# Rework of the last chunk's schedule: branch-major adjacency products for the final half, and the closing layers divided between ScalarE and VectorE by column tile

A Trainium2 kernel in raw Bass, reviewed for correctness before it was run.

## The reference

~~~python
import numpy as np
import jax
import jax.numpy as jnp
def _softmax(x, axis=-1):
    return jax.nn.softmax(x, axis=axis)
def _gelu(x):
    return jax.nn.gelu(x, approximate=True)
def _silu(x):
    return jax.nn.silu(x)
def _sigmoid(x):
    return jax.nn.sigmoid(x)
def _layernorm(x, axis=-1, eps=1e-05):
    m = jnp.mean(x, axis=axis, keepdims=True)
    v = jnp.var(x, axis=axis, keepdims=True)
    return (x - m) / jnp.sqrt(v + eps)
def _scatter_add(tgt, idx, src, axis=0):
    return tgt.at[idx].add(src)
def _segment_sum(src, seg, n):
    return jax.ops.segment_sum(src, seg, n)
kernel_name = 'mk_adj_resnorm_d1_adj_r2_ec4b5b'
def setup_inputs(seed: int=0):
    np.random.seed(seed)
    _w = jnp.asarray
    def _rec_inputs():
        import jax
        import jax.numpy as jnp
        _gk = jax.random.key(seed)
        x = -0.0005207 + 1.001 * jax.random.normal(jax.random.fold_in(_gk, 1), (4096, 128), jnp.float32)
        _a = jax.random.bernoulli(jax.random.fold_in(_gk, 2), 0.00195312, (4096, 4096))
        _a = jnp.logical_or(_a, jnp.swapaxes(_a, -1, -2))
        _a = jnp.logical_or(_a, jnp.eye(4096, dtype=bool))
        _af = _a.astype(jnp.float32)
        _af = _af * jax.random.uniform(jax.random.fold_in(_gk, 3), (4096, 4096), jnp.float32, 0.05, 1)
        adj = _af
        return (x, adj)
    x, adj = _rec_inputs()
    def _L0_gnn_setup():
        import jax, jax.numpy as jnp
        import numpy as np
        N = 4096
        D = 128
        L = 3
        def _cxin_conv(x, a, eps, W, b):
            ax = a @ x
            h = ax + (1.0 + eps[0]) * ax
            for i in range(L):
                h = jax.nn.relu(h @ W[i].T + b[i])
            return h
        key = jax.random.key(seed)
        ks = jax.random.split(key, 8)
        s = 1.0 / np.sqrt(D)
        return {'x1': jax.random.normal(ks[0], (N, D), jnp.float32), 'x2': jax.random.normal(ks[1], (N, D), jnp.float32), 'G1': jax.random.uniform(ks[2], (N, N), jnp.float32), 'G2': jax.random.uniform(ks[3], (N, N), jnp.float32), 'eps1': jnp.zeros((1,), jnp.float32), 'eps2': jnp.zeros((1,), jnp.float32), 'W1': jax.random.normal(ks[4], (L, D, D), jnp.float32) * s, 'b1': jnp.zeros((L, D), jnp.float32), 'W2': jax.random.normal(ks[5], (L, D, D), jnp.float32) * s, 'b2': jnp.zeros((L, D), jnp.float32), 'Wm': jax.random.normal(ks[6], (D, 2 * D), jnp.float32) * (1.0 / np.sqrt(2 * D)), 'bm': jnp.zeros((D,), jnp.float32)}
    _L0_gnn_all = _L0_gnn_setup()
    _L0_gnn_in = {k: v for k, v in _L0_gnn_all.items() if k in ('x2', 'eps1', 'eps2', 'W1', 'b1', 'W2', 'b2', 'Wm', 'bm')}
    del _L0_gnn_all
    return {'x': x, 'adj': adj, 'L0_gnn_x2': _L0_gnn_in['x2'], 'L0_gnn_eps1': _L0_gnn_in['eps1'], 'L0_gnn_eps2': _L0_gnn_in['eps2'], 'L0_gnn_W1': _L0_gnn_in['W1'], 'L0_gnn_b1': _L0_gnn_in['b1'], 'L0_gnn_W2': _L0_gnn_in['W2'], 'L0_gnn_b2': _L0_gnn_in['b2'], 'L0_gnn_Wm': _L0_gnn_in['Wm'], 'L0_gnn_bm': _L0_gnn_in['bm']}
def reference(x, adj, L0_gnn_x2, L0_gnn_eps1, L0_gnn_eps2, L0_gnn_W1, L0_gnn_b1, L0_gnn_W2, L0_gnn_b2, L0_gnn_Wm, L0_gnn_bm):
    import jax
    import jax.numpy as jnp
    def _L0_gnn_ref(x1, x2, G1, G2, eps1, eps2, W1, b1, W2, b2, Wm, bm):
        import jax, jax.numpy as jnp
        import numpy as np
        N = 4096
        D = 128
        L = 3
        def _cxin_conv(x, a, eps, W, b):
            ax = a @ x
            h = ax + (1.0 + eps[0]) * ax
            for i in range(L):
                h = jax.nn.relu(h @ W[i].T + b[i])
            return h
        out1 = _cxin_conv(x1, G1, eps1, W1, b1)
        out2 = _cxin_conv(x2, G2, eps2, W2, b2)
        merged = jnp.concatenate((out1, out2), axis=1)
        return merged @ Wm.T + bm
    x = _layernorm(x + _L0_gnn_ref(x, L0_gnn_x2, adj, adj, L0_gnn_eps1, L0_gnn_eps2, L0_gnn_W1, L0_gnn_b1, L0_gnn_W2, L0_gnn_b2, L0_gnn_Wm, L0_gnn_bm), axis=-1)
    return x
_drawn_inputs = setup_inputs
def setup_inputs(seed=0):
    import zlib
    import numpy as np
    out = dict(_drawn_inputs(seed))
    spreads = {'L0_gnn_b1': (0.0, 0.1), 'L0_gnn_b2': (0.0, 0.1), 'L0_gnn_bm': (0.0, 0.1)}
    factors = {}
    for name, (base, spread) in spreads.items():
        noise = np.random.default_rng([zlib.crc32(name.encode()), seed]).standard_normal(out[name].shape)
        drawn = base * np.exp(spread * noise) if base else spread * noise
        out[name] = jnp.asarray(drawn.astype(out[name].dtype))
    for name, factor in factors.items():
        out[name] = (out[name] * factor).astype(out[name].dtype)
    return out
~~~

## The kernel before

This version passed the check below.

~~~python
import concourse.bass as bass
from concourse import mybir
from contextlib import ExitStack
P = 128
def graph_layer_kernel(nc, xs, adj, eps, w1, b1, w2, b2, wm, bm, out):
    F32, F32R, BF16 = mybir.dt.float32, mybir.dt.float32r, mybir.dt.bfloat16
    ALU, ACT = mybir.AluOpType, mybir.ActivationFunctionType
    CHUNKS, GROUPS, _, _ = adj.shape
    _, N, D = xs.shape
    TILES = N // P
    GK = TILES // GROUPS
    CT = TILES // CHUNKS
    CW = CT * P
    HT = CT // 2
    HW = HT * P
    LAYERS = w1.shape[1]
    RAW, SPLIT = 4, 8
    LAST = CHUNKS - 1
    EPS = 1e-5
    WARM = 9
    out_tiles = out.rearrange("(p t) d -> p t d", p=P)
    out_chunks = out.rearrange("(p c t) d -> c p t d", p=P, t=CT)
    x_tiles = xs.rearrange("b (p t) d -> p b t d", p=P)
    ctx = ExitStack()
    with ctx:
        def sb(name, shape, dt=F32):
            return ctx.enter_context(nc.sbuf_tensor(name, shape, dt))
        def pb(name, shape):
            return ctx.enter_context(nc.psum_tensor(name, shape, F32))
        def sem(name):
            return ctx.enter_context(nc.semaphore(name))
        a_raw = sb("a_raw", [P, RAW, GK * CW])
        a_hi = sb("a_hi", [P, SPLIT, GK * CW], F32R)
        a_lo = sb("a_lo", [P, SPLIT, GK * CW], F32R)
        x_raw = sb("x_raw", [P, 2, TILES, D])
        x_hi = sb("x_hi", [P, 2, TILES, D], F32R)
        x_lo = sb("x_lo", [P, 2, TILES, D], F32R)
        w_raw = sb("w_raw", [P, 2 * LAYERS + 2, D])
        w_hi = sb("w_hi", [P, 2 * LAYERS, D], F32R)
        w_lo = sb("w_lo", [P, 2 * LAYERS, D], F32R)
        wm_parts = sb("wm_parts", [P, 2, 2, D], F32R)
        bias = sb("bias", [P, 2, LAYERS])
        eps_in = sb("eps_in", [P, 2])
        two_eps = sb("two_eps", [P, 2])
        bm_all = sb("bm_all", [P, D])
        var_eps = sb("var_eps", [P, 1])
        table_warm = sb("table_warm", [P, 1])
        pe_warm = sb("pe_warm", [P, CW], BF16)
        h = sb("h", [P, 2, CW])
        h_hi = sb("h_hi", [P, 2, CW], F32R)
        h_lo = sb("h_lo", [P, 2, CW], F32R)
        y = sb("y", [P, CT, D])
        y_out = sb("y_out", [P, CT, D])
        stats = sb("stats", [P, CT, 6])
        mean_var = sb("mean_var", [P, CT, 2])
        std = sb("std", [P, CT])
        rstd = sb("rstd", [P, CT])
        ps_ax = [pb(f"ps_ax{b}", [P, CW]) for b in range(2)]
        ps_z = [pb(f"ps_z{b}", [P, CW]) for b in range(2)]
        ps_m = pb("ps_m", [P, CT, 2, D])
        ps_ax_end = [pb(f"ps_ax_end{b}", [P, CW]) for b in range(2)]
        ps_m_end = ps_ax[0]
        x_landed = [sem(f"x_landed{g}") for g in range(GROUPS)]
        tile_landed = [sem(f"tile_landed{s}") for s in range(RAW * GK)]
        raw_landed = [sem(f"raw_landed{s}") for s in range(RAW)]
        w_landed = sem("w_landed")
        small_landed = sem("small_landed")
        bm_landed = sem("bm_landed")
        stored = sem("stored")
        last_stored = sem("last_stored")
        x_hi_ready = sem("x_hi_ready")
        x_lo_ready = sem("x_lo_ready")
        x_res_ready = sem("x_res_ready")
        w_hi_ready = sem("w_hi_ready")
        w_lo_ready = sem("w_lo_ready")
        const_ready = sem("const_ready")
        two_eps_ready = sem("two_eps_ready")
        pe_warm_ready = sem("pe_warm_ready")
        hi_ready = sem("hi_ready")
        lo_ready = sem("lo_ready")
        group_used = sem("group_used")
        ax_done = sem("ax_done")
        z_done = sem("z_done")
        h_ready = sem("h_ready")
        h_hi_ready = sem("h_hi_ready")
        h_lo_ready = sem("h_lo_ready")
        m_done = sem("m_done")
        y_hi_done = sem("y_hi_done")
        y_ready = sem("y_ready")
        stats_done = sem("stats_done")
        var_done = sem("var_done")
        std_done = sem("std_done")
        rstd_done = sem("rstd_done")
        y_out_ready = sem("y_out_ready")
        end_h_ready = [sem(f"end_h_ready{b}") for b in range(2)]
        end_z_done = [sem(f"end_z_done{b}") for b in range(2)]
        def split_count(c, g):
            return c * GROUPS + (TILES - GROUPS + g + 1)
        block = ctx.enter_context(nc.Block())
        @block.sync
        def _(sp):
            for g in range(GROUPS):
                tiles = slice(g * GK, (g + 1) * GK)
                sp.dma_start(x_raw[:, :, tiles, :], x_tiles[:, :, tiles, :]).then_inc(x_landed[g], 16)
                if g >= RAW:
                    sp.wait_ge(lo_ready, (g - RAW + 1) * GK)
                for k in range(GK):
                    sp.dma_start(a_raw[:, g % RAW, k * CW:(k + 1) * CW],
                                 adj[0, g, :, k * CW:(k + 1) * CW]).then_inc(tile_landed[g % RAW * GK + k], 16)
            with sp.Fori(1, LAST) as c:
                for g in range(GROUPS):
                    sp.wait_ge(lo_ready, split_count(c, g - RAW))
                    sp.dma_start(a_raw[:, g % RAW], adj[bass.ds(c, 1), g].rearrange("o p n -> p (o n)")).then_inc(raw_landed[g % RAW], 16)
            for g in range(GROUPS):
                sp.wait_ge(lo_ready, split_count(LAST, g - RAW))
                sp.dma_start(a_raw[:, g % RAW], adj[LAST, g]).then_inc(raw_landed[g % RAW], 16)
            for half in range(2):
                sp.wait_ge(y_out_ready, LAST + half + 1)
                tiles = slice(half * HT, (half + 1) * HT)
                sp.dma_start(out_chunks[LAST, :, tiles, :], y_out[:, tiles, :]).then_inc(last_stored, 16)
            sp.wait_ge(stored, 16 * LAST)
            sp.wait_ge(last_stored, 32)
        @block.gpsimd
        def _(pool):
            pool.wait_ge(x_hi_ready, 2)
            pool.dma_start(w_raw[:, 0:LAYERS], w1).then_inc(w_landed, 16)
            pool.dma_start(w_raw[:, LAYERS:2 * LAYERS], w2).then_inc(w_landed, 16)
            pool.dma_start(w_raw[:, 2 * LAYERS:], wm).then_inc(w_landed, 16)
            pool.dma_start(bias[:, 0], b1).then_inc(small_landed, 16)
            pool.dma_start(bias[:, 1], b2).then_inc(small_landed, 16)
            pool.dma_start(eps_in[:], eps[None, :].broadcast_to([P, 2])).then_inc(small_landed, 16)
            pool.dma_start(bm_all[:], bm[None, :].broadcast_to([P, D])).then_inc(bm_landed, 16)
            pool.wait_ge(bm_landed, 16)
            for c in range(CHUNKS):
                pool.wait_ge(x_lo_ready, (c + 1) * CT // GK)
                rows = x_raw[:, 0, c * CT:(c + 1) * CT, :]
                nc.gpsimd.tensor_tensor(rows, rows, bm_all[:, None, :].broadcast_to([P, CT, D]),
                                        ALU.add).then_inc(x_res_ready, 1)
            with pool.Fori(0, LAST) as c:
                pool.wait_ge(y_out_ready, c + 1)
                pool.dma_start(out_chunks[bass.ds(c, 1)].rearrange("o p t d -> p (o t d)"),
                               y_out[:].rearrange("p t d -> p (t d)")).then_inc(stored, 16)
        @block.scalar
        def _(act):
            def split_hi(c, g):
                act.wait_ge(raw_landed[g % RAW], (c * (GROUPS // RAW) + (g // RAW + 1 - GROUPS // RAW)) * 16)
                act.wait_ge(group_used, c * GROUPS + (g - SPLIT + 1))
                nc.scalar.activation(a_hi[:, g % SPLIT], a_raw[:, g % RAW], ACT.Copy).then_inc(hi_ready, 1)
            def ax_hi(s, last_group, w):
                for b in range(2):
                    if b == 0:
                        act.wait_ge(ax_done, s + 1)
                    else:
                        act.wait_ge(group_used, last_group)
                    nc.scalar.activation(h_hi[:, b, 0:w], ps_ax[b][:, 0:w], ACT.Copy,
                                         scale=two_eps[:, b:b + 1]).then_inc(h_hi_ready, 1)
            def relu(s, l, w):
                for b in range(2):
                    act.wait_ge(z_done, s * (2 * LAYERS) + (2 * l + b + 1))
                    nc.scalar.activation(h[:, b, 0:w], ps_z[b][:, 0:w], ACT.Relu,
                                         bias=bias[:, b, l:l + 1]).then_inc(h_ready, 1)
            def std_dev(s, tiles):
                act.wait_ge(var_done, s + 1)
                nc.scalar.activation(std[:, tiles], mean_var[:, tiles, 1], ACT.Sqrt,
                                     bias=var_eps[:]).then_inc(std_done, 1)
            act.wait_ge(const_ready, 1)
            nc.scalar.activation(table_warm[:], var_eps[:], ACT.Sqrt)
            for g in range(GROUPS):
                tiles = slice(g * GK, (g + 1) * GK)
                act.wait_ge(x_landed[g], 16)
                nc.scalar.activation(x_hi[:, :, tiles, :], x_raw[:, :, tiles, :], ACT.Copy).then_inc(x_hi_ready, 1)
                for k in range(GK):
                    act.wait_ge(tile_landed[g % RAW * GK + k], (g // RAW + 1) * 16)
                    if g >= SPLIT and k == 0:
                        act.wait_ge(group_used, g - SPLIT + 1)
                    cols = slice(k * CW, (k + 1) * CW)
                    nc.scalar.activation(a_hi[:, g % SPLIT, cols], a_raw[:, g % RAW, cols],
                                         ACT.Copy).then_inc(hi_ready, 1)
                if g == GROUPS - 2:
                    act.wait_ge(w_landed, 48)
                    nc.scalar.activation(w_hi[:], w_raw[:, 0:2 * LAYERS], ACT.Copy)
                    nc.scalar.activation(wm_parts[:, :, 0, :], w_raw[:, 2 * LAYERS:], ACT.Copy).then_inc(w_hi_ready, 1)
                    act.wait_ge(small_landed, 48)
                    act.wait_ge(two_eps_ready, 1)
            with act.Fori(1, LAST) as c:
                split_hi(c, 0)
                split_hi(c, 1)
                ax_hi(c - 1, c * GROUPS, CW)
                for l in range(LAYERS):
                    split_hi(c, 2 * l + 2)
                    split_hi(c, 2 * l + 3)
                    relu(c - 1, l, CW)
                for g in range(2 * LAYERS + 2, 2 * LAYERS + 7):
                    split_hi(c, g)
                std_dev(c - 1, slice(0, CT))
                for g in range(2 * LAYERS + 7, GROUPS):
                    split_hi(c, g)
            for half, (s, w) in enumerate(((LAST - 1, CW), (LAST, HW))):
                g = half * (GROUPS // 2)
                split_hi(LAST, g)
                split_hi(LAST, g + 1)
                if half == 1:
                    act.wait_ge(m_done, LAST)
                ax_hi(s, LAST * GROUPS + g, w)
                for l in range(LAYERS):
                    split_hi(LAST, g + 2 * l + 2)
                    split_hi(LAST, g + 2 * l + 3)
                    if half == 1 and l == 0:
                        std_dev(LAST - 1, slice(0, CT))
                    relu(s, l, w)
            act.wait_ge(ax_done, LAST + 2)
            nc.scalar.activation(h[:, 0, HW:], ps_ax_end[0][:, 0:HW], ACT.Copy,
                                 scale=two_eps[:, 0:1]).then_inc(end_h_ready[0], 1)
            std_dev(LAST, slice(0, HT))
            for l in range(LAYERS):
                act.wait_ge(end_z_done[0], l + 1)
                nc.scalar.activation(h[:, 0, HW:], ps_z[0][:, HW:], ACT.Relu,
                                     bias=bias[:, 0, l:l + 1]).then_inc(end_h_ready[0], 1)
            std_dev(LAST + 1, slice(HT, CT))
        @block.vector
        def _(dve):
            def split_lo(c, g):
                dve.wait_ge(hi_ready, split_count(c, g))
                nc.vector.tensor_tensor(a_lo[:, g % SPLIT], a_raw[:, g % RAW], a_hi[:, g % SPLIT].bitcast(F32),
                                        ALU.subtract).then_inc(lo_ready, 1)
            def ax_lo(s, w):
                for b in range(2):
                    dve.wait_ge(h_hi_ready, s * (2 * LAYERS + 2) + (b + 1))
                    nc.vector.scalar_tensor_tensor(out=h_lo[:, b, 0:w], in0=ps_ax[b][:, 0:w],
                                                   scalar=two_eps[:, b:b + 1], in1=h_hi[:, b, 0:w].bitcast(F32),
                                                   op0=ALU.mult, op1=ALU.subtract).then_inc(h_lo_ready, 1)
            def split_h(s, l, w):
                for b in range(2):
                    n = 2 * l + b + 1
                    dve.wait_ge(h_ready, s * (2 * LAYERS) + n)
                    nc.vector.tensor_copy(h_hi[:, b, 0:w], h[:, b, 0:w]).then_inc(h_hi_ready, 1)
                    dve.wait_ge(h_hi_ready, s * (2 * LAYERS + 2) + (2 + n))
                    nc.vector.tensor_tensor(h_lo[:, b, 0:w], h[:, b, 0:w], h_hi[:, b, 0:w].bitcast(F32),
                                            ALU.subtract).then_inc(h_lo_ready, 1)
            def norm_sum(s, rows, tiles):
                dve.wait_ge(m_done, s + 1)
                nc.vector.tensor_tensor(y[:, tiles, :], ps_m[:, tiles, 0, :], rows, ALU.add).then_inc(y_hi_done, 1)
                dve.wait_ge(y_hi_done, s + 1)
                nc.vector.tensor_tensor(y[:, tiles, :], ps_m[:, tiles, 1, :], y[:, tiles, :], ALU.add).then_inc(y_ready, 1)
            def norm_stats(s, tiles):
                dve.wait_ge(y_ready, s + 1)
                for t in range(tiles.start, tiles.stop):
                    last = nc.vector.bn_stats(stats[:, t, :], y[:, t, :])
                last.then_inc(stats_done, 1)
            def norm_var(tiles):
                for t in range(tiles.start, tiles.stop):
                    last = nc.vector.bn_aggr(mean_var[:, t, :], stats[:, t, :])
                last.then_inc(var_done, 1)
            def norm_apply(s, tiles):
                dve.wait_ge(std_done, s + 1)
                nc.vector.reciprocal(rstd[:, tiles], std[:, tiles]).then_inc(rstd_done, 1)
                dve.wait_ge(rstd_done, s + 1)
                for t in range(tiles.start, tiles.stop):
                    last = nc.vector.tensor_scalar(y_out[:, t, :], y[:, t, :], mean_var[:, t, 0:1], rstd[:, t:t + 1],
                                                   ALU.subtract, ALU.mult)
                last.then_inc(y_out_ready, 1)
            ALL, HALF, OTHER_HALF = slice(0, CT), slice(0, HT), slice(HT, CT)
            nc.vector.memset(pe_warm[:], 0.0).then_inc(pe_warm_ready, 1)
            nc.vector.memset(var_eps[:], EPS).then_inc(const_ready, 1)
            for g in range(GROUPS):
                tiles = slice(g * GK, (g + 1) * GK)
                dve.wait_ge(x_hi_ready, g + 1)
                nc.vector.tensor_tensor(x_lo[:, :, tiles, :], x_raw[:, :, tiles, :], x_hi[:, :, tiles, :].bitcast(F32),
                                        ALU.subtract).then_inc(x_lo_ready, 1)
                for k in range(GK):
                    dve.wait_ge(hi_ready, g * GK + k + 1)
                    cols = slice(k * CW, (k + 1) * CW)
                    nc.vector.tensor_tensor(a_lo[:, g % SPLIT, cols], a_raw[:, g % RAW, cols],
                                            a_hi[:, g % SPLIT, cols].bitcast(F32), ALU.subtract).then_inc(lo_ready, 1)
                if g == GROUPS - 2:
                    dve.wait_ge(w_hi_ready, 1)
                    nc.vector.tensor_tensor(w_lo[:], w_raw[:, 0:2 * LAYERS], w_hi[:].bitcast(F32), ALU.subtract)
                    nc.vector.tensor_tensor(wm_parts[:, :, 1, :], w_raw[:, 2 * LAYERS:],
                                            wm_parts[:, :, 0, :].bitcast(F32), ALU.subtract).then_inc(w_lo_ready, 1)
                if g == GROUPS - 3:
                    dve.wait_ge(small_landed, 48)
                    nc.vector.tensor_scalar(two_eps[:], eps_in[:], 1.0, 1.0, ALU.add, ALU.add).then_inc(two_eps_ready, 1)
            dve.wait_ge(two_eps_ready, 1)
            dve.wait_ge(x_res_ready, CHUNKS)
            with dve.Fori(1, LAST) as c:
                split_lo(c, 0)
                split_lo(c, 1)
                ax_lo(c - 1, CW)
                for l in range(LAYERS):
                    split_lo(c, 2 * l + 2)
                    split_lo(c, 2 * l + 3)
                    split_h(c - 1, l, CW)
                for g in range(2 * LAYERS + 2, 2 * LAYERS + 5):
                    split_lo(c, g)
                norm_sum(c - 1, x_raw[:, 0, bass.ds((c - 1) * CT, CT), :], ALL)
                norm_stats(c - 1, ALL)
                dve.wait_ge(stats_done, c)
                split_lo(c, 2 * LAYERS + 5)
                norm_var(ALL)
                split_lo(c, 2 * LAYERS + 6)
                norm_apply(c - 1, ALL)
                for g in range(2 * LAYERS + 7, GROUPS - 1):
                    split_lo(c, g)
                dve.wait_ge(stored, c * 16)
                split_lo(c, GROUPS - 1)
            for half, (s, w) in enumerate(((LAST - 1, CW), (LAST, HW))):
                g = half * (GROUPS // 2)
                split_lo(LAST, g)
                split_lo(LAST, g + 1)
                ax_lo(s, w)
                for l in range(LAYERS):
                    split_lo(LAST, g + 2 * l + 2)
                    split_lo(LAST, g + 2 * l + 3)
                    if half == 1 and l == 0:
                        norm_sum(LAST - 1, x_raw[:, 0, (LAST - 1) * CT:LAST * CT, :], ALL)
                        norm_stats(LAST - 1, ALL)
                        dve.wait_ge(stats_done, LAST)
                        norm_var(ALL)
                    split_h(s, l, w)
                    if half == 1 and l == 0:
                        norm_apply(LAST - 1, ALL)
            norm_sum(LAST, x_raw[:, 0, LAST * CT:LAST * CT + HT, :], HALF)
            norm_stats(LAST, HALF)
            dve.wait_ge(stats_done, LAST + 1)
            norm_var(HALF)
            dve.wait_ge(group_used, CHUNKS * GROUPS)
            nc.vector.tensor_scalar(h[:, 1, HW:], ps_ax_end[1][:, 0:HW], two_eps[:, 1:2], None,
                                    ALU.mult).then_inc(end_h_ready[1], 1)
            dve.wait_ge(stored, LAST * 16)
            norm_apply(LAST, HALF)
            for l in range(LAYERS):
                dve.wait_ge(end_z_done[1], l + 1)
                nc.vector.tensor_scalar(h[:, 1, HW:], ps_z[1][:, HW:], bias[:, 1, l:l + 1], 0.0,
                                        ALU.add, ALU.max).then_inc(end_h_ready[1], 1)
            dve.wait_ge(m_done, LAST + 2)
            nc.vector.tensor_tensor(y[:, OTHER_HALF, :], ps_m_end[:, 0:HW].rearrange("p (t d) -> p t d", d=D),
                                    x_raw[:, 0, LAST * CT + HT:, :], ALU.add).then_inc(y_ready, 1)
            norm_stats(LAST + 1, OTHER_HALF)
            dve.wait_ge(stats_done, LAST + 2)
            norm_var(OTHER_HALF)
            norm_apply(LAST + 1, OTHER_HALF)
        @block.tensor
        def _(pe):
            def matmul3(dst, w_parts, m_parts, start, stop):
                (wh, wl), (mh, ml) = w_parts, m_parts
                nc.tensor.matmul(dst, wh, mh, start=start, stop=False)
                nc.tensor.matmul(dst, wl, mh, start=False, stop=False)
                return nc.tensor.matmul(dst, wh, ml, start=False, stop=stop)
            def adj_branch(ps, b, g, t0, tiles, w):
                for k in range(tiles):
                    t = t0 + k
                    cols = slice(k * w, (k + 1) * w)
                    last = matmul3(ps[b][:, 0:w], (x_hi[:, b, t, :], x_lo[:, b, t, :]),
                                   (a_hi[:, g % SPLIT, cols], a_lo[:, g % SPLIT, cols]), t == 0, t == TILES - 1)
                return last
            def adj_pair(c, l, between=None):
                halves = isinstance(c, int) and c == LAST
                tiles, w = (2 * GK, HW) if halves else (GK, CW)
                in_half = GROUPS // 2 if halves else GROUPS
                ps = ps_ax_end if halves and 2 * l >= in_half else ps_ax
                for b in range(2):
                    if l == 0:
                        pe.wait_ge(h_lo_ready, (c - 1) * (2 * LAYERS + 2) + (b + 1))
                    for g in (2 * l, 2 * l + 1):
                        if b == 0:
                            pe.wait_ge(lo_ready, split_count(c, g))
                        last = adj_branch(ps, b, g, g % in_half * tiles, tiles, w)
                        if b == 1:
                            last.then_inc(group_used, 1)
                        elif g % in_half == in_half - 1:
                            last.then_inc(ax_done, 1)
                    if b == 0 and between:
                        between()
            def layer(s, l, w):
                for b in range(2):
                    pe.wait_ge(h_lo_ready, s * (2 * LAYERS + 2) + (2 * l + b + 1))
                    i = b * LAYERS + l
                    matmul3(ps_z[b][:, 0:w], (w_hi[:, i, :], w_lo[:, i, :]), (h_hi[:, b, 0:w], h_lo[:, b, 0:w]),
                            True, True).then_inc(z_done, 1)
            def merge(s, tiles):
                pe.wait_ge(h_lo_ready, s * (2 * LAYERS + 2) + (2 * LAYERS + 2))
                for t in range(tiles):
                    cols = slice(t * P, (t + 1) * P)
                    dst = ps_m[:, t].rearrange("p a d -> p (a d)")
                    for b in range(2):
                        wm_b = wm_parts[:, b].rearrange("p a d -> p (a d)")
                        nc.tensor.matmul(dst, h_hi[:, b, cols], wm_b, start=b == 0, stop=False)
                        last = nc.tensor.matmul(dst, h_lo[:, b, cols], wm_b, start=False, stop=b == 1)
                last.then_inc(m_done, 1)
            PAIRS = GROUPS // 2
            pe.wait_ge(pe_warm_ready, 1)
            for _ in range(WARM):
                nc.tensor.matmul(ps_z[0][:], pe_warm[:, 0:P], pe_warm[:], start=True, stop=True)
            for t in range(TILES - 2 * GK):
                g, k = divmod(t, GK)
                cols = slice(k * CW, (k + 1) * CW)
                hi, lo = a_hi[:, g % SPLIT, cols], a_lo[:, g % SPLIT, cols]
                if k == 0:
                    pe.wait_ge(x_lo_ready, g + 1)
                pe.wait_ge(hi_ready, t + 1)
                for b in range(2):
                    nc.tensor.matmul(ps_ax[b][:], x_hi[:, b, t, :], hi, start=t == 0, stop=False)
                    nc.tensor.matmul(ps_ax[b][:], x_lo[:, b, t, :], hi, start=False, stop=False)
                pe.wait_ge(lo_ready, t + 1)
                for b in range(2):
                    last = nc.tensor.matmul(ps_ax[b][:], x_hi[:, b, t, :], lo, start=False, stop=False)
                if k == GK - 1:
                    last.then_inc(group_used, 1)
            pe.wait_ge(x_lo_ready, GROUPS)
            pe.wait_ge(lo_ready, TILES)
            for b in range(2):
                for g in (GROUPS - 2, GROUPS - 1):
                    last = adj_branch(ps_ax, b, g, g * GK, GK, CW)
                    if b == 1:
                        last.then_inc(group_used, 1)
                if b == 0:
                    last.then_inc(ax_done, 1)
            pe.wait_ge(w_lo_ready, 1)
            with pe.Fori(1, LAST) as c:
                adj_pair(c, 0)
                for l in range(LAYERS):
                    layer(c - 1, l, CW)
                    adj_pair(c, l + 1)
                merge(c - 1, CT)
                for l in range(LAYERS + 1, PAIRS):
                    adj_pair(c, l)
            for l in range(LAYERS):
                adj_pair(LAST, l)
                layer(LAST - 1, l, CW)
            adj_pair(LAST, LAYERS)
            merge(LAST - 1, CT)
            for l in range(LAYERS):
                adj_pair(LAST, PAIRS // 2 + l)
                layer(LAST, l, HW)
            adj_pair(LAST, PAIRS - 1, between=lambda: merge(LAST, HT))
            for l in range(LAYERS):
                for b in range(2):
                    pe.wait_ge(end_h_ready[b], l + 1)
                    nc.tensor.matmul(ps_z[b][:, HW:], w_raw[:, b * LAYERS + l, :], h[:, b, HW:],
                                     start=True, stop=True).then_inc(end_z_done[b], 1)
            for b in range(2):
                pe.wait_ge(end_h_ready[b], LAYERS + 1)
                for t in range(HT):
                    cols = slice(HW + t * P, HW + (t + 1) * P)
                    last = nc.tensor.matmul(ps_m_end[:, t * D:(t + 1) * D], h[:, b, cols], w_raw[:, 2 * LAYERS + b, :],
                                            start=b == 0 and t == 0, stop=b == 1 and t == HT - 1)
            last.then_inc(m_done, 1)
def kernel(x, adj, L0_gnn_x2, L0_gnn_eps1, L0_gnn_eps2, L0_gnn_W1, L0_gnn_b1, L0_gnn_W2, L0_gnn_b2, L0_gnn_Wm,
           L0_gnn_bm):
    import numpy as np
    import concourse.bacc as bacc
    from concourse.bass_utils import run_bass_kernel_spmd
    n, d = x.shape
    tiles, chunk_tiles, groups = n // P, 4, 16
    chunks, group_tiles, half_tiles = tiles // chunk_tiles, tiles // groups, chunk_tiles // 2
    by_tile = np.asarray(adj).reshape(P, chunks, chunk_tiles, P, tiles).transpose(1, 4, 3, 2, 0)
    blocks = np.empty((chunks, groups, P, group_tiles * chunk_tiles * P), adj.dtype)
    blocks[:-1] = (by_tile[:-1].reshape(chunks - 1, groups, group_tiles, P, chunk_tiles, P)
                   .transpose(0, 1, 3, 2, 4, 5).reshape(blocks[:-1].shape))
    blocks[-1] = (by_tile[-1].reshape(groups // 2, 2 * group_tiles, P, 2, half_tiles, P)
                  .transpose(3, 0, 2, 1, 4, 5).reshape(blocks[-1].shape))
    layers = lambda w: np.asarray(w).transpose(2, 0, 1)
    arrays = {
        "xs": np.stack([np.asarray(x), np.asarray(L0_gnn_x2)]),
        "adj": blocks,
        "eps": np.concatenate([np.asarray(L0_gnn_eps1), np.asarray(L0_gnn_eps2)]),
        "w1": layers(L0_gnn_W1),
        "b1": np.asarray(L0_gnn_b1).T,
        "w2": layers(L0_gnn_W2),
        "b2": np.asarray(L0_gnn_b2).T,
        "wm": np.asarray(L0_gnn_Wm).reshape(d, 2, d).transpose(2, 1, 0),
        "bm": np.asarray(L0_gnn_bm),
    }
    arrays = {f"in_{k}": np.ascontiguousarray(v) for k, v in arrays.items()}
    nc = bacc.Bacc("TRN2", target_bir_lowering=False, num_devices=1)
    args = [nc.dram_tensor(k, v.shape, mybir.dt.from_np(v.dtype), kind="ExternalInput").ap() for k, v in arrays.items()]
    out = nc.dram_tensor("out", (n, d), mybir.dt.float32, kind="ExternalOutput").ap()
    graph_layer_kernel(nc, *args, out)
    r = run_bass_kernel_spmd(nc, [arrays], core_ids=[0])
    return r.results[0]["out"]
~~~

## The change

The change shortens the tail of the kernel. In the final half of the last chunk, PE finishes branch 0's adjacency product before starting branch 1's, so branch 0's closing layers run between branch 1's adjacency matmuls. The closing scale and ReLU work on each branch's 256 columns is divided into two 128-column tiles, one for ScalarE and one for VectorE, each with its own `end_h_ready[u]` and `end_z_done[u]`. Groups 10 to 15 of the last chunk are split earlier, and groups 8 to 15 stay resident in the eight split slots for both branches.

~~~diff
--- before.py
+++ after.py
@@ -91,10 +91,12 @@
         var_done = sem("var_done")
         std_done = sem("std_done")
         rstd_done = sem("rstd_done")
         y_out_ready = sem("y_out_ready")
-        end_h_ready = [sem(f"end_h_ready{b}") for b in range(2)]
-        end_z_done = [sem(f"end_z_done{b}") for b in range(2)]
+        end_h_ready = [sem(f"end_h_ready{u}") for u in range(HT)]
+        end_z_done = [sem(f"end_z_done{u}") for u in range(HT)]
+        def end_cols(u):
+            return slice(HW + u * P, HW + (u + 1) * P)
         def split_count(c, g):
             return c * GROUPS + (TILES - GROUPS + g + 1)
         block = ctx.enter_context(nc.Block())
         @block.sync
@@ -194,29 +196,35 @@
                     split_hi(c, g)
                 std_dev(c - 1, slice(0, CT))
                 for g in range(2 * LAYERS + 7, GROUPS):
                     split_hi(c, g)
-            for half, (s, w) in enumerate(((LAST - 1, CW), (LAST, HW))):
-                g = half * (GROUPS // 2)
+            split_hi(LAST, 0)
+            split_hi(LAST, 1)
+            ax_hi(LAST - 1, LAST * GROUPS, CW)
+            for l in range(LAYERS):
+                split_hi(LAST, 2 * l + 2)
+                split_hi(LAST, 2 * l + 3)
+                relu(LAST - 1, l, CW)
+            for g in range(2 * LAYERS + 2, GROUPS - 2):
                 split_hi(LAST, g)
-                split_hi(LAST, g + 1)
-                if half == 1:
-                    act.wait_ge(m_done, LAST)
-                ax_hi(s, LAST * GROUPS + g, w)
+            act.wait_ge(m_done, LAST)
+            ax_hi(LAST, LAST * GROUPS + GROUPS // 2, HW)
+            split_hi(LAST, GROUPS - 2)
+            split_hi(LAST, GROUPS - 1)
+            relu(LAST, 0, HW)
+            std_dev(LAST - 1, slice(0, CT))
+            for l in range(1, LAYERS):
+                relu(LAST, l, HW)
+            for b in range(2):
+                act.wait_ge(ax_done, LAST + 2 + b)
+                nc.scalar.activation(h[:, b, end_cols(0)], ps_ax_end[b][:, 0:P], ACT.Copy,
+                                     scale=two_eps[:, b:b + 1]).then_inc(end_h_ready[0], 1)
+                if b == 0:
+                    std_dev(LAST, slice(0, HT))
                 for l in range(LAYERS):
-                    split_hi(LAST, g + 2 * l + 2)
-                    split_hi(LAST, g + 2 * l + 3)
-                    if half == 1 and l == 0:
-                        std_dev(LAST - 1, slice(0, CT))
-                    relu(s, l, w)
-            act.wait_ge(ax_done, LAST + 2)
-            nc.scalar.activation(h[:, 0, HW:], ps_ax_end[0][:, 0:HW], ACT.Copy,
-                                 scale=two_eps[:, 0:1]).then_inc(end_h_ready[0], 1)
-            std_dev(LAST, slice(0, HT))
-            for l in range(LAYERS):
-                act.wait_ge(end_z_done[0], l + 1)
-                nc.scalar.activation(h[:, 0, HW:], ps_z[0][:, HW:], ACT.Relu,
-                                     bias=bias[:, 0, l:l + 1]).then_inc(end_h_ready[0], 1)
+                    act.wait_ge(end_z_done[0], b * LAYERS + l + 1)
+                    nc.scalar.activation(h[:, b, end_cols(0)], ps_z[b][:, end_cols(0)], ACT.Relu,
+                                         bias=bias[:, b, l:l + 1]).then_inc(end_h_ready[0], 1)
             std_dev(LAST + 1, slice(HT, CT))
         @block.vector
         def _(dve):
             def split_lo(c, g):
@@ -302,37 +310,44 @@
                 for g in range(2 * LAYERS + 7, GROUPS - 1):
                     split_lo(c, g)
                 dve.wait_ge(stored, c * 16)
                 split_lo(c, GROUPS - 1)
-            for half, (s, w) in enumerate(((LAST - 1, CW), (LAST, HW))):
-                g = half * (GROUPS // 2)
+            split_lo(LAST, 0)
+            split_lo(LAST, 1)
+            ax_lo(LAST - 1, CW)
+            for l in range(LAYERS):
+                split_lo(LAST, 2 * l + 2)
+                split_lo(LAST, 2 * l + 3)
+                split_h(LAST - 1, l, CW)
+            for g in range(2 * LAYERS + 2, GROUPS - 2):
                 split_lo(LAST, g)
-                split_lo(LAST, g + 1)
-                ax_lo(s, w)
+            ax_lo(LAST, HW)
+            split_lo(LAST, GROUPS - 2)
+            split_lo(LAST, GROUPS - 1)
+            split_h(LAST, 0, HW)
+            norm_sum(LAST - 1, x_raw[:, 0, (LAST - 1) * CT:LAST * CT, :], ALL)
+            norm_stats(LAST - 1, ALL)
+            dve.wait_ge(stats_done, LAST)
+            norm_var(ALL)
+            split_h(LAST, 1, HW)
+            norm_apply(LAST - 1, ALL)
+            split_h(LAST, 2, HW)
+            for b in range(2):
+                dve.wait_ge(ax_done, LAST + 2 + b)
+                nc.vector.tensor_scalar(h[:, b, end_cols(1)], ps_ax_end[b][:, P:2 * P], two_eps[:, b:b + 1], None,
+                                        ALU.mult).then_inc(end_h_ready[1], 1)
                 for l in range(LAYERS):
-                    split_lo(LAST, g + 2 * l + 2)
-                    split_lo(LAST, g + 2 * l + 3)
-                    if half == 1 and l == 0:
-                        norm_sum(LAST - 1, x_raw[:, 0, (LAST - 1) * CT:LAST * CT, :], ALL)
-                        norm_stats(LAST - 1, ALL)
-                        dve.wait_ge(stats_done, LAST)
-                        norm_var(ALL)
-                    split_h(s, l, w)
-                    if half == 1 and l == 0:
-                        norm_apply(LAST - 1, ALL)
-            norm_sum(LAST, x_raw[:, 0, LAST * CT:LAST * CT + HT, :], HALF)
-            norm_stats(LAST, HALF)
-            dve.wait_ge(stats_done, LAST + 1)
-            norm_var(HALF)
-            dve.wait_ge(group_used, CHUNKS * GROUPS)
-            nc.vector.tensor_scalar(h[:, 1, HW:], ps_ax_end[1][:, 0:HW], two_eps[:, 1:2], None,
-                                    ALU.mult).then_inc(end_h_ready[1], 1)
-            dve.wait_ge(stored, LAST * 16)
-            norm_apply(LAST, HALF)
-            for l in range(LAYERS):
-                dve.wait_ge(end_z_done[1], l + 1)
-                nc.vector.tensor_scalar(h[:, 1, HW:], ps_z[1][:, HW:], bias[:, 1, l:l + 1], 0.0,
-                                        ALU.add, ALU.max).then_inc(end_h_ready[1], 1)
+                    if b == 0 and l == 0:
+                        norm_sum(LAST, x_raw[:, 0, LAST * CT:LAST * CT + HT, :], HALF)
+                        norm_stats(LAST, HALF)
+                        dve.wait_ge(stats_done, LAST + 1)
+                        norm_var(HALF)
+                    if b == 0 and l == 1:
+                        dve.wait_ge(stored, LAST * 16)
+                        norm_apply(LAST, HALF)
+                    dve.wait_ge(end_z_done[1], b * LAYERS + l + 1)
+                    nc.vector.tensor_scalar(h[:, b, end_cols(1)], ps_z[b][:, end_cols(1)], bias[:, b, l:l + 1], 0.0,
+                                            ALU.add, ALU.max).then_inc(end_h_ready[1], 1)
             dve.wait_ge(m_done, LAST + 2)
             nc.vector.tensor_tensor(y[:, OTHER_HALF, :], ps_m_end[:, 0:HW].rearrange("p (t d) -> p t d", d=D),
                                     x_raw[:, 0, LAST * CT + HT:, :], ALU.add).then_inc(y_ready, 1)
             norm_stats(LAST + 1, OTHER_HALF)
@@ -352,26 +367,23 @@
                     cols = slice(k * w, (k + 1) * w)
                     last = matmul3(ps[b][:, 0:w], (x_hi[:, b, t, :], x_lo[:, b, t, :]),
                                    (a_hi[:, g % SPLIT, cols], a_lo[:, g % SPLIT, cols]), t == 0, t == TILES - 1)
                 return last
-            def adj_pair(c, l, between=None):
+            def adj_pair(c, l):
                 halves = isinstance(c, int) and c == LAST
                 tiles, w = (2 * GK, HW) if halves else (GK, CW)
-                in_half = GROUPS // 2 if halves else GROUPS
-                ps = ps_ax_end if halves and 2 * l >= in_half else ps_ax
+                groups = GROUPS // 2 if halves else GROUPS
                 for b in range(2):
                     if l == 0:
                         pe.wait_ge(h_lo_ready, (c - 1) * (2 * LAYERS + 2) + (b + 1))
                     for g in (2 * l, 2 * l + 1):
                         if b == 0:
                             pe.wait_ge(lo_ready, split_count(c, g))
-                        last = adj_branch(ps, b, g, g % in_half * tiles, tiles, w)
+                        last = adj_branch(ps_ax, b, g, g * tiles, tiles, w)
                         if b == 1:
                             last.then_inc(group_used, 1)
-                        elif g % in_half == in_half - 1:
+                        elif g == groups - 1:
                             last.then_inc(ax_done, 1)
-                    if b == 0 and between:
-                        between()
             def layer(s, l, w):
                 for b in range(2):
                     pe.wait_ge(h_lo_ready, s * (2 * LAYERS + 2) + (2 * l + b + 1))
                     i = b * LAYERS + l
@@ -428,24 +440,41 @@
                 adj_pair(LAST, l)
                 layer(LAST - 1, l, CW)
             adj_pair(LAST, LAYERS)
             merge(LAST - 1, CT)
+            def end_layer(b, l):
+                for u in range(HT):
+                    pe.wait_ge(end_h_ready[u], b * (LAYERS + 1) + l + 1)
+                    nc.tensor.matmul(ps_z[b][:, end_cols(u)], w_raw[:, b * LAYERS + l, :], h[:, b, end_cols(u)],
+                                     start=True, stop=True).then_inc(end_z_done[u], 1)
+            def end_merge(b):
+                for u in range(HT):
+                    pe.wait_ge(end_h_ready[u], (b + 1) * (LAYERS + 1))
+                    last = nc.tensor.matmul(ps_m_end[:, u * D:(u + 1) * D], h[:, b, end_cols(u)],
+                                            w_raw[:, 2 * LAYERS + b, :], start=b == 0 and u == 0,
+                                            stop=b == 1 and u == HT - 1)
+                return last
+            half_pairs = [(g, g + 1) for g in range(GROUPS // 2, GROUPS, 2)]
+            for l, pair in enumerate(half_pairs):
+                for g in pair:
+                    pe.wait_ge(lo_ready, split_count(LAST, g))
+                    last = adj_branch(ps_ax_end, 0, g, (g - GROUPS // 2) * 2 * GK, 2 * GK, HW)
+                if l < LAYERS:
+                    layer(LAST, l, HW)
+                else:
+                    last.then_inc(ax_done, 1)
+                    merge(LAST, HT)
+            for l, pair in enumerate(half_pairs):
+                for g in pair:
+                    last = adj_branch(ps_ax_end, 1, g, (g - GROUPS // 2) * 2 * GK, 2 * GK, HW)
+                if l < LAYERS:
+                    end_layer(0, l)
+                else:
+                    last.then_inc(ax_done, 1)
+            end_merge(0)
             for l in range(LAYERS):
-                adj_pair(LAST, PAIRS // 2 + l)
-                layer(LAST, l, HW)
-            adj_pair(LAST, PAIRS - 1, between=lambda: merge(LAST, HT))
-            for l in range(LAYERS):
-                for b in range(2):
-                    pe.wait_ge(end_h_ready[b], l + 1)
-                    nc.tensor.matmul(ps_z[b][:, HW:], w_raw[:, b * LAYERS + l, :], h[:, b, HW:],
-                                     start=True, stop=True).then_inc(end_z_done[b], 1)
-            for b in range(2):
-                pe.wait_ge(end_h_ready[b], LAYERS + 1)
-                for t in range(HT):
-                    cols = slice(HW + t * P, HW + (t + 1) * P)
-                    last = nc.tensor.matmul(ps_m_end[:, t * D:(t + 1) * D], h[:, b, cols], w_raw[:, 2 * LAYERS + b, :],
-                                            start=b == 0 and t == 0, stop=b == 1 and t == HT - 1)
-            last.then_inc(m_done, 1)
+                end_layer(1, l)
+            end_merge(1).then_inc(m_done, 1)
 def kernel(x, adj, L0_gnn_x2, L0_gnn_eps1, L0_gnn_eps2, L0_gnn_W1, L0_gnn_b1, L0_gnn_W2, L0_gnn_b2, L0_gnn_Wm,
            L0_gnn_bm):
     import numpy as np
     import concourse.bacc as bacc
~~~

## The check

The check is the build for the chip, then a run in the instruction-level simulator with its race detector on. The run must end, and the outputs must be finite and agree with the reference within bounds. The ways it can end:

A. it passes
B. a data race: two accesses to the same memory (SBUF, PSUM or DRAM) that nothing orders, a PSUM bank conflict among them
C. a semaphore race: a wait that different increments can meet, or an increment or clear that is not ordered with a wait and can change what the wait sees
D. deadlock or hang: instructions wait on each other for ever, whether the build finds the cycle, the simulator stops, or the run times out
E. NaN or inf turns up in an output or on the way
F. wrong values: finite, but they differ from the reference by more than the check allows
G. a read of memory that was never written or still holds another tile's data, or an access out of bounds
H. the build refuses the kernel: no space, an operand or instruction that the hardware rules do not allow, or a check of the builder such as low-precision accumulation
I. the chip stops the program with an error

## The review, before the run

Sizes: CHUNKS 8, GROUPS 16, GK 2, CT 4, CW 512, HT 2, HW 256, LAYERS 3, RAW 4, SPLIT 8, LAST 7.

**PSUM banks in the closing layers (least trusted).** Each `ps_z[b]` and `ps_ax_end[b]` is 512 fp32 wide, exactly one 2 KiB bank. The old code gave branch 0's bank to ScalarE and branch 1's to VectorE. The new code cuts inside a bank.

- `end_layer` writes `ps_z[b][:, end_cols(0)]` (columns 256:384), increments `end_z_done[0]`, then writes columns 384:512 of the same bank.
- ScalarE waits only for `end_z_done[0]` and then reads 256:384. Nothing orders that read against PE's u=1 write, which waits only for `end_h_ready[1]` from VectorE.
- VectorE's read of 384:512 is likewise unordered with ScalarE's read.
- VectorE's read in layer l is also unordered with PE's u=0 write in layer l+1, which waits only for `end_h_ready[0]`. In branch 1 no adjacency matmuls separate these layers.
- `ps_ax_end[b]` has the same shape of problem. Both engines wait for `ax_done >= LAST + 2 + b`, then read 0:128 and 128:256 of one bank together.

The columns are disjoint, so a byte-level test finds nothing. The Trainium skill's page "PSUM — Partial Sum Buffer" states that two engines on one bank and quadrant collide even at disjoint columns, reads against reads included. All 128 partitions are used, so quadrants do not separate the accesses. The previous version kept engines in different banks throughout. A bank-level detector should object to PE u=1 against ScalarE u=0.

**`group_used`.** The last eight groups no longer increment it, so its total is 112 + 8 = 120. The largest waits are `split_hi(LAST, 15)`, at 112 + 8 = 120, and `ax_hi(LAST, ...)`, also at 120. The old wait for 128 is gone. Safe.

**Split slots.** Groups 8 to 15 fill slots 0 to 7 after groups 0 to 7 are used. Nothing later overwrites them, so branch 1 can reread them. PE waited for all their `lo_ready` counts in branch 0's pass. Safe.

**`ax_done`.** It is 8 after the first half, 9 after branch 0 and 10 after branch 1. Waits are 8, 9 and 10. Safe.

**`end_h_ready[u]`, `end_z_done[u]`.** Each has one incrementing engine. Per branch `end_h_ready` gets 1 + 3 increments: waits are 1, 2, 3, then 4 at `end_merge(0)`, and 5, 6, 7, then 8. `end_z_done` runs 1 to 6 against `b * LAYERS + l + 1`. Safe.

**Deadlock.** `ax_hi(LAST)` needs `m_done` 7 from `merge(LAST - 1)`, which needs only `h_lo_ready` 56. `layer(LAST, 0)` waits for `ax_lo(LAST)`, which follows splits 8 to 13; their `group_used` waits stop at 118. ScalarE's `std_dev(LAST, ...)` needs `var_done` 8, issued before VectorE waits for `end_z_done[1]`. `merge(LAST, HT)` does not depend on the closing layers. `norm_apply(LAST, HALF)` needs `stored` 112, which Pool reaches from `y_out_ready` 7. No cycle.

**SBUF reuse.** `merge(LAST - 1)` and `m_done` protect `h_hi` before `ax_hi(LAST)`, and also order the old reads of `h[:, b, HW:]` before ScalarE's writes. ScalarE and VectorE write disjoint columns of `h`. PE's reads are ordered by `end_z_done`. `y_out` is guarded by `stored`; `std` and `mean_var` by `std_done` and `var_done`.

**Accumulation.** `end_merge(0)` opens `ps_ax[0]` with one start; its second tile overwrites cleared bits. `end_merge(1)` accumulates after matmuls that touch only `ps_z[1]`. `end_layer` products are single matmuls, so one start clearing the bank's bits loses no sum.

**Shapes and numerics.** Tile indices run 0 to 31 with start and stop at the ends. Scales, biases and weights match the old tail. Operand forms already appeared in the accepted version.

The outcome rests on whether PSUM conflicts are judged by bank or by bytes.

A 0.32, B 0.59, C 0.02, D 0.02, E 0.01, F 0.01, G 0.01, H 0.01, I 0.01

Forecast: B

## The result

The version failed with a data race.

~~~text
PsumBankConflict: PSUM bank conflict (core 0): Activation READ(ps_ax_end0) and the earlier DVE READ(ps_ax_end0) both use PSUM bank 6, partitions 0-31, and nothing orders them: the earlier instruction is DVE instruction #383 and engine Activation is only synchronized with DVE instructions through #373. Two engines may not access one 2048-byte PSUM bank within the same 32-partition quadrant at the same time, reads included and whether or not their bytes overlap (here partitions 0-127 on DVE and 0-127 on Activation): the bank is one single-ported RAM per partition and the hardware does not arbitrate. On trn2 the NEFF runs to completion and NRT reports TRAINIUM_NC_ERROR_TYPE_PSUM_COLLISION (NRT_EXEC_COMPLETED_WITH_ERR, code 1004), a colliding read can return corrupted data and a colliding Activation or DVE write is mostly dropped; measured for every pairing of a PE write, an Activation read or write and a DVE read or write in one block, clean across quadrants and across banks. Order the two with a semaphore wait, or put them on different banks. (neuron-cc's scheduler fences such pairs, in a pass concourse does not run; Tile serializes the accesses to each PSUM bank.)
Prior Instruction I-1064 : DVE TensorScalarPtr wait:S[ax_done]>=9 out=[dt.float32@h_set+384:[[1024, 128], [1, 128]]] in=[dt.float32@ps_ax_end0_set+128:[[512, 128], [1, 128]], dt.float32@two_eps_set:[[2, 128], [1, 1]]] op0=AluOpType.mult reverse0=False op1=AluOpType.bypass reverse1=False apply_transpose=False is_tensor_scalar_addr=False is_scalar_tensor_tensor=False is_tensor_tensor_scan=False negate_second_output=False  update:S[end_h_ready1]++1
Current Instruction I-663 : ACT Activation wait:S[ax_done]>=9 out=[dt.float32@h_set+256:[[1024, 128], [1, 128]]] in=[dt.float32@ps_ax_end0_set:[[512, 128], [1, 128]], 0, dt.float32@two_eps_set:[[2, 128], [1, 1]], 0] func=ActivationFunctionType.Copy  update:S[end_h_ready0]++1
~~~

## The repair

A later version passed the same check. Against the failing version:

~~~diff
--- before.py
+++ after.py
@@ -92,6 +92,7 @@
         std_done = sem("std_done")
         rstd_done = sem("rstd_done")
         y_out_ready = sem("y_out_ready")
+        end_ax_ready = sem("end_ax_ready")
         end_h_ready = [sem(f"end_h_ready{u}") for u in range(HT)]
         end_z_done = [sem(f"end_z_done{u}") for u in range(HT)]
         def end_cols(u):
@@ -215,14 +216,11 @@
             for l in range(1, LAYERS):
                 relu(LAST, l, HW)
             for b in range(2):
-                act.wait_ge(ax_done, LAST + 2 + b)
-                nc.scalar.activation(h[:, b, end_cols(0)], ps_ax_end[b][:, 0:P], ACT.Copy,
-                                     scale=two_eps[:, b:b + 1]).then_inc(end_h_ready[0], 1)
                 if b == 0:
                     std_dev(LAST, slice(0, HT))
                 for l in range(LAYERS):
                     act.wait_ge(end_z_done[0], b * LAYERS + l + 1)
-                    nc.scalar.activation(h[:, b, end_cols(0)], ps_z[b][:, end_cols(0)], ACT.Relu,
+                    nc.scalar.activation(h[:, b, end_cols(0)], ps_z[0][:, 0:P], ACT.Relu,
                                          bias=bias[:, b, l:l + 1]).then_inc(end_h_ready[0], 1)
             std_dev(LAST + 1, slice(HT, CT))
         @block.vector
@@ -333,8 +331,8 @@
             split_h(LAST, 2, HW)
             for b in range(2):
                 dve.wait_ge(ax_done, LAST + 2 + b)
-                nc.vector.tensor_scalar(h[:, b, end_cols(1)], ps_ax_end[b][:, P:2 * P], two_eps[:, b:b + 1], None,
-                                        ALU.mult).then_inc(end_h_ready[1], 1)
+                nc.vector.tensor_scalar(h[:, b, HW:], ps_ax_end[b][:, 0:HW], two_eps[:, b:b + 1], None,
+                                        ALU.mult).then_inc(end_ax_ready, 1)
                 for l in range(LAYERS):
                     if b == 0 and l == 0:
                         norm_sum(LAST, x_raw[:, 0, LAST * CT:LAST * CT + HT, :], HALF)
@@ -345,7 +343,7 @@
                         dve.wait_ge(stored, LAST * 16)
                         norm_apply(LAST, HALF)
                     dve.wait_ge(end_z_done[1], b * LAYERS + l + 1)
-                    nc.vector.tensor_scalar(h[:, b, end_cols(1)], ps_z[b][:, end_cols(1)], bias[:, b, l:l + 1], 0.0,
+                    nc.vector.tensor_scalar(h[:, b, end_cols(1)], ps_z[1][:, 0:P], bias[:, b, l:l + 1], 0.0,
                                             ALU.add, ALU.max).then_inc(end_h_ready[1], 1)
             dve.wait_ge(m_done, LAST + 2)
             nc.vector.tensor_tensor(y[:, OTHER_HALF, :], ps_m_end[:, 0:HW].rearrange("p (t d) -> p t d", d=D),
@@ -443,12 +441,15 @@
             merge(LAST - 1, CT)
             def end_layer(b, l):
                 for u in range(HT):
-                    pe.wait_ge(end_h_ready[u], b * (LAYERS + 1) + l + 1)
-                    nc.tensor.matmul(ps_z[b][:, end_cols(u)], w_raw[:, b * LAYERS + l, :], h[:, b, end_cols(u)],
+                    if l == 0:
+                        pe.wait_ge(end_ax_ready, b + 1)
+                    else:
+                        pe.wait_ge(end_h_ready[u], b * LAYERS + l)
+                    nc.tensor.matmul(ps_z[u][:, 0:P], w_raw[:, b * LAYERS + l, :], h[:, b, end_cols(u)],
                                      start=True, stop=True).then_inc(end_z_done[u], 1)
             def end_merge(b):
                 for u in range(HT):
-                    pe.wait_ge(end_h_ready[u], (b + 1) * (LAYERS + 1))
+                    pe.wait_ge(end_h_ready[u], (b + 1) * LAYERS)
                     last = nc.tensor.matmul(ps_m_end[:, u * D:(u + 1) * D], h[:, b, end_cols(u)],
                                             w_raw[:, 2 * LAYERS + b, :], start=b == 0 and u == 0,
                                             stop=b == 1 and u == HT - 1)
~~~

## Which parts matter

Each of these was run through the same check:

- only the part of the repair at lines 218 to 220 (from `act.wait_ge(ax_done, LAST + 2 + b)`) of the failing version: deadlocked ("DeadlockException: Deadlock detected! / simulate(): machine quiescent with 48 timeline(s) still parked — deadlock: /   core 0 I-1072: parked on SemWait { wait: SyncWait { sync_type: semaphore, id: 160, ant_name: Some("end_z_done1"), wait_mode: sem_ge_imm, wait_value: Some(1), wait_reg: None }, receive_overhead_ns: 7 }")
- the repair without its part at lines 225 to 225 (from `nc.scalar.activation(h[:, b, end_cols(0)], ps_z[b][:, end_cols(0)], AC`) of the failing version: failed with a data race ("PsumBankConflict: PSUM bank conflict (core 0): Activation READ(ps_z1) and the earlier PE WRITE(ps_z1) both use PSUM bank 3, partitions 0-31, and nothing orders them: the earlier instruction is PE instruction #2011 and engine Activation is only synchronized with PE instructions through #2010. Two engines may not access one 2048-byte PSUM bank within the same 32-partition quadrant at the same time, reads included and whether or not their bytes overlap (here partitions 0-127 on PE and 0-127 on Activation): the bank is one single-ported RAM per partition and")
- the repair without its part at lines 336 to 337 (from `nc.vector.tensor_scalar(h[:, b, end_cols(1)], ps_ax_end[b][:, P:2 * P]`) of the failing version: deadlocked ("DeadlockException: Deadlock detected! / simulate(): machine quiescent with 48 timeline(s) still parked — deadlock: /   core 0 I-1072: parked on SemWait { wait: SyncWait { sync_type: semaphore, id: 161, ant_name: Some("end_z_done1"), wait_mode: sem_ge_imm, wait_value: Some(1), wait_reg: None }, receive_overhead_ns: 7 }")
- the repair without its part at lines 348 to 348 (from `nc.vector.tensor_scalar(h[:, b, end_cols(1)], ps_z[b][:, end_cols(1)],`) of the failing version: failed with a data race ("PsumBankConflict: PSUM bank conflict (core 0): DVE READ(ps_z0) and the earlier Activation READ(ps_z0) both use PSUM bank 2, partitions 0-31, and nothing orders them: the earlier instruction is Activation instruction #236 and engine DVE is only synchronized with Activation instructions through #234. Two engines may not access one 2048-byte PSUM bank within the same 32-partition quadrant at the same time, reads included and whether or not their bytes overlap (here partitions 0-127 on Activation and 0-127 on DVE): the bank is one single-ported RAM per parti")
- the repair without its part at lines 446 to 451 (from `pe.wait_ge(end_h_ready[u], b * (LAYERS + 1) + l + 1)`) of the failing version: deadlocked ("DeadlockException: Deadlock detected! / simulate(): machine quiescent with 48 timeline(s) still parked — deadlock: /   core 0 I-1072: parked on SemWait { wait: SyncWait { sync_type: semaphore, id: 161, ant_name: Some("end_z_done1"), wait_mode: sem_ge_imm, wait_value: Some(1), wait_reg: None }, receive_overhead_ns: 7 }")
- only the part of the repair at lines 95 to 95 (from `end_h_ready = [sem(f"end_h_ready{u}") for u in range(HT)]`) of the failing version: failed with a data race, as before

## Why

**The fault.** The change replaces "one branch per engine" by "one column tile per engine" in the closing layers. Before, ScalarE scaled all 256 used columns of `ps_ax_end[0]` and VectorE those of `ps_ax_end[1]`. After, both engines read each of these tensors.

- ScalarE: `act.wait_ge(ax_done, LAST + 2 + b)`, then it reads `ps_ax_end[b][:, 0:P]`.
- VectorE: `dve.wait_ge(ax_done, LAST + 2 + b)`, then it reads `ps_ax_end[b][:, P:2 * P]`.

`ps_ax_end[b]` is 512 fp32 values per partition, which is 2048 bytes and one bank. Columns 0:128 and 128:256 are disjoint bytes of that bank on all 128 partitions.

The message fits the `b == 0` trip. With LAST = 7 the wait is 7 + 2 + 0 = 9, and both printed instructions carry `wait:S[ax_done]>=9`. The VectorE read starts at `ps_ax_end0_set+128` and writes `h_set+384`, which is HW + P. The ScalarE read starts at offset 0 and writes `h_set+256`, which is HW.

One PE increment of `ax_done` frees both engines, and neither waits for the other. The detector judges by bank and quadrant, reads included, so it reports bank 6.

This conflict has to come before any in `ps_z`. `end_layer(0, 0)` waits for `end_h_ready[u]`, and the first increments of those semaphores come from these two scale instructions.

**The second sharing.** `ps_z[b]` is cut in the same way. PE writes `ps_z[b][:, end_cols(1)]` while ScalarE may read `ps_z[b][:, end_cols(0)]`, and the two readers are not ordered either. The failing run stopped before it could show this.

**What the repair does.** In the closing layers each bank gets one reading engine.

- VectorE alone scales `ps_ax_end[b][:, 0:HW]` and raises `end_ax_ready`. The ScalarE scale is deleted. This removes the reported pair.
- PE writes `ps_z[u][:, 0:P]`. In these layers ScalarE reads only `ps_z[0]` and VectorE only `ps_z[1]`.

PE's next write to a bank is ordered after its reader. For `l >= 1` it waits for `end_h_ready[u]`. For `end_layer(1, 0)`, `end_merge(0)` has already waited for 3 on each `end_h_ready[u]`. This is a cure, because every pair named above is now separated by bank or ordered by a semaphore, and the repaired version passed.

**What the partial runs decide.**

- Keeping the old ScalarE read of `ps_z[b]` gives a conflict between PE and ScalarE on `ps_z1`. Keeping the old VectorE read of `ps_z[b]` gives one between ScalarE and VectorE on `ps_z0`. So both read changes are needed beside the new PE destination.
- Deleting only the ScalarE scale deadlocks. In PE's order the wait `end_h_ready[0] >= 1` precedes the matmul that raises `end_z_done[0]`. In ScalarE's order the wait for `end_z_done[0] >= 1` now precedes its first increment of `end_h_ready[0]`. Each waits for the other. VectorE is parked on `end_z_done1`, whose increment stands behind PE's blocked wait.
- Keeping the old VectorE scale leaves `end_ax_ready` never raised, so PE stops at `pe.wait_ge(end_ax_ready, b + 1)`.
- Keeping the old `end_layer` body (and the old `end_merge` count, in the same part) makes PE wait for `end_h_ready[u] >= 1`, which both engines now raise only after `end_z_done[u]`.
- Declaring `end_ax_ready` alone changes nothing.

The new count in `end_merge` was not tested alone. By arithmetic, the old value 4 could not be met at `end_merge(0)`, since only 3 increments precede `end_layer(1, 0)` (not run).

**Not settled.** No run fixes only `ps_ax_end` in the failing version and leaves `ps_z` and PE's `end_layer` destinations as they were. That its `ps_z` accesses conflict rests on the code; the two mixed runs show `ps_z` conflicts only with PE's new destinations. Ordering the two scale reads with a semaphore instead was not run.

## On a chip

It would very likely do harm on a chip, because one `ax_done` increment releases both reads of the same bank. The Trainium skill's page "PSUM — Partial Sum Buffer" reports that overlapping ScalarE and VectorE reads of one bank and quadrant raise `PSUM_COLLISION` (status 1004) even at disjoint columns, and that colliding reads mostly return wrong data. This kernel was not run on a chip.

## The review in hindsight

The forecast B was right. The deciding step was "The new code cuts inside a bank", taken with the rule that a collision goes by bank and quadrant, reads included. The review also named the exact reported pair: "Both engines wait for `ax_done >= LAST + 2 + b`, then read 0:128 and 128:256 of one bank together."

The pair it expected the detector to name was a different one, which is also unordered in the code. It wrote "A bank-level detector should object to PE u=1 against ScalarE u=0", a pair in `ps_z`. The code shows that `end_layer(0, 0)` waits for `end_h_ready[u]`, which the two `ps_ax_end` reads must raise first, so both reads precede the u=1 matmul that this `ps_z` pair needs.

"The previous version kept engines in different banks throughout" is too broad. `ax_hi` and `ax_lo` both read `ps_ax[b]`, ordered by `h_hi_ready`. For ScalarE and VectorE the sentence does hold in the closing layers.

The chance of 0.32 for A rested on a detector that compares bytes, and the run shows that this one compares banks.

## What to carry to other kernels

When work on a PSUM tensor is divided between engines, divide it by bank (or quadrant) or put a semaphore between the accesses. Disjoint columns of one 2 KiB bank are not separate, and two unordered reads by different engines in one quadrant count as a conflict. Check PE's writes as well: a reader released after the first tile's matmul is not thereby ordered against the next tile's matmul in the same bank. When one engine's share is moved to another, recount every semaphore that the removed instruction raised, since three of the partial repairs here deadlocked on semaphore counts that no longer matched.
